# A change to a kernel

A Trainium2 kernel in raw Bass. Each change is traced through the code before it is run; then its result is given, and at the end why.

## The inputs

From the reference program:

~~~python
kernel_name = 'mk_conv_preact_d2_conv_nchw384_34d6cf'
~~~

The reference program's inputs, by name, type and shape:

~~~text
x: float32 [8, 384, 64, 64]
L0_conv_Wq: float32 [384, 384]
L0_conv_bq: float32 [384]
L0_conv_Wk: float32 [384, 384]
L0_conv_bk: float32 [384]
L0_conv_Wv: float32 [384, 384]
L0_conv_bv: float32 [384]
L0_conv_Wfc: float32 [384, 384]
L0_conv_bfc: float32 [384]
L1_conv_fft_filter: float32 [384, 8, 5]
L1_conv_w_in: float32 [384, 384]
L1_conv_w_dw: float32 [384, 1, 3, 3]
L1_conv_w_out: float32 [384, 192]
~~~

## The kernel

This version passes the check below. Parts that the changes do not touch are left out, as marked.

~~~python
import math
import numpy as np
import concourse.bass as bass
from concourse import mybir
from contextlib import ExitStack
B, C, H, W = 8, 384, 64, 64
NTOK = H * W
P = 128
KB = C // P
CHUNK = 512
NCH = NTOK // CHUNK
ROWS = CHUNK // W
TPC = CHUNK // P
NT = NCH * TPC
HEADS, HD = 6, 64
HALF = C // 2
ROT = HALF // 2
GROUP = C // 32
PATCH = 8
HP, WP = H + 2, W + 2
TAPS = 9
# ... lines 22 to 27 stand in the diff
NE = len(EARLY)
ND = NE + len(LATE)
LAST = [(6, 2), (6, 0), (7, 2), (7, 0), (8, 2), (8, 0), (6, 1), (7, 1), (8, 1)]
# ... lines 31 to 34 left out
def rotary_tables():
    inv = (np.float32(1.0) / np.float32(THETA) ** (np.arange(0, HALF, 2, dtype=np.float32) / np.float32(HALF))).astype(np.float32)
    part = np.arange(P)
    rows = (np.arange(NT)[None, :] * (P // W) + part[:, None] // W).astype(np.float32)
# ... lines 39 to 41 left out
    nf = ROT // 2
# ... lines 43 to 91 left out
def build_program(nc, x, wqkv_t, bqk, bv, wfc_t, bfc, filt, w_in_t, w_dw, w_out_t,
# ... lines 93 to 96 left out
    x_v = x.rearrange("b (p k) (c n) -> b p k c n", p=P, n=CHUNK)
    out_v = out.rearrange("b (p k) (c n) -> b p k c n", p=P, n=CHUNK)
    x1_dram = nc.dram_tensor("x1_scratch", (images, C, NTOK), fp32, kind="Internal").ap()
    x1_v = x1_dram.rearrange("b (p k) (c n) -> b p k c n", p=P, n=CHUNK)
    ctx = ExitStack()
    with ctx:
        def sb(name, shape, dt=fp32):
            return ctx.enter_context(nc.sbuf_tensor(name, shape, dt))
        def sem(name):
            return ctx.enter_context(nc.semaphore(name))
        t_cosh = sb("t_cosh", [P, NT, ROT])
        t_sinh = sb("t_sinh", [P, NT, ROT])
        t_csw = sb("t_csw", [P, 2, ROT])
# ... lines 110 to 113 left out
        w_hi = sb("w_hi", [P, KB, 3 * C], fp32r)
        w_lo = sb("w_lo", [P, KB, 3 * C], fp32r)
        qkbias = sb("qkbias", [P, 2 * C])
# ... lines 117 to 124 left out
        g_hi = sb("g_hi", [P, CHUNK], fp32r)
        g_lo = sb("g_lo", [P, CHUNK], fp32r)
        g_half = sb("g_half", [P, CHUNK], fp32r)
        g_top = sb("g_top", [P, CHUNK], fp32r)
# ... lines 129 to 143 left out
        nrm = sb("nrm", [P, TPC * HEADS])
        big = sb("big", [P, KB * HP * WP])
        q_all = big[:, 0:NT * C].rearrange("p (t c) -> p t c", c=C)
        first_x = big[:, 0:KB * NTOK].rearrange("p (c k n) -> p c k n", c=NCH, k=KB)
        filt_img = big[:, :].rearrange("p (k y z) -> p k y z", k=KB, z=WP)
        xr = sb("xr", [P, 2, KB, CHUNK])
        def overlay(*variants):
            made = []
            for variant in variants[:-1]:
                with ExitStack() as inner:
# ... lines 154 to 165 stand in the diff
            [("w_raw", [P, KB, 3 * C], fp32)],
            [("qn", [P, 2, TPC, C], fp32), ("proj", [P, CHUNK], fp32)],
# ... lines 168 to 179 stand in the diff
        s_cst = sem("s_cst")
        s_tab = sem("s_tab")
        s_late = sem("s_late")
# ... lines 183 to 196 left out
        s_lo = sem("s_lo")
        s_xfree = sem("s_xfree")
        s_qkv = sem("s_qkv")
        s_rope = sem("s_rope")
        s_add = sem("s_add")
        s_bias = sem("s_bias")
        s_exp = sem("s_exp")
# ... lines 204 to 215 left out
        s_qt = sem("s_qt")
        s_ql = sem("s_ql")
# ... lines 218 to 232 left out
        s_dw = sem("s_dw")
        s_gel = sem("s_gel")
        s_gate = sem("s_gate")
# ... lines 236 to 241 stand in the diff
                 s_gate: 2, s_gel: 2, s_rest: 2, s_st[0]: 16, s_st[1]: 16}
        def steps(total, body):
            for c in range(total):
                body(c, c // 2, c, c % 2)
        def within(edge, a, b, off=0):
            return edge is None or a <= edge + off < b
        def chunk_of(view, i, c):
            return view[ds(i, 1), :, :, ds(c, 1), :].rearrange("b p k c n -> (b p) k (c n)")
        SPLIT = [(0, HALF, HD ** -0.5), (HALF, 2 * HALF, 1.0), (2 * HALF, 3 * HALF, HD ** -0.5),
# ... lines 251 to 256 stand in the diff
            return ap.rearrange("p (r w s) -> p w r s", r=ROWS, s=16)
        def out_bank(c, m):
            if c == NCH - 1:
# ... lines 260 to 265 left out
        def _(sp):
# ... lines 267 to 272 left out
            sp.dma_start(w_raw[:, 0, C:3 * C], bqk[0:1, :].to_broadcast([P, 2 * C])).then_inc(s_raw, 16)
            sp.dma_start(w_raw[:, :, 0:C], w_in_t.rearrange("(p k) n -> p k n", p=P)).then_inc(s_raw, 16)
            for dst, src in ((t_mats, mats), (t_gavg, gavg), (bfc_c, bfc), (wdw, w_dw),
                             (wout_raw, w_out_t)):
                sp.dma_start(dst[:], src).then_inc(s_cst, 16)
# ... lines 278 to 281 left out
            for c in range(2):
                sp.dma_start(xa[:, c], x_v[0, :, :, c, :]).then_inc(s_xa[c], 16)
            for dst, src in ((t_csw, cs_w), (t_cosh, cos_h), (t_sinh, sin_h)):
                sp.dma_start(dst[:], src).then_inc(s_tab, 16)
            sp.dma_start(bv_bc[:], bv[0:1, :].to_broadcast([P, C])).then_inc(s_late, 16)
# ... lines 287 to 290 left out
            for i in range(images):
# ... lines 292 to 297 left out
                def load_a(c, h, edge, par):
                    wait(s_lo, (i * 16 + c) * 3 + 9)
                    sp.dma_start(xa[:, par], chunk_of(x_v, i, c + 2)).then_inc(s_xa[par], 16)
# ... lines 301 to 315 left out
                def load_c(c, h, par):
                    wait(s_lo, (i * 16 + c + NCH) * 3 + 3)
                    wait(s_st[par], (i * 8 + h + 2) * 16)
                    sp.dma_start(xa[:, par], chunk_of(x1_v, i, c)).then_inc(s_xa[par], 16)
# ... lines 320 to 322 left out
                def part_c(c, h, edge, par):
                    if within(edge, 0, NCH, 2):
                        load_c(c + 2, h + 1, par)
                    if edge in (NCH - 2, NCH - 1) and i + 1 < images:
                        wait(s_lo, (i * 16 + c + (NCH + 2)) * 3 + 3)
                        sp.dma_start(xa[:, par], chunk_of(x_v, i + 1, c - (NCH - 2)))\
# ... lines 329 to 340 left out
        def _(gp):
# ... lines 342 to 347 left out
            def low_part(m, k, par, patches=False):
                gp.wait_ge(s_hi, m * 3 + (k + 1))
                dst, src, hi = x_lo[:, par, k], xa[:, par, k], x_hi[:, par, k].bitcast(fp32)
                if patches:
                    dst, hi = (ap.rearrange("p (w r s) -> p w r s", r=ROWS, s=16) for ap in (dst, hi))
                    src = by_patches(src)
# ... lines 354 to 361 stand in the diff
            for i in range(images):
                rotated_sum(i * NT, 0)
                def part_a(c, h, edge, par):
                    T = (i * 8 + c) * 4
                    for j in range(TPC):
                        if j < KB and within(edge, 0, NCH, 1):
                            low_part(i * 16 + c + 1, j, 1 - par)
# ... lines 369 to 374 stand in the diff
                    n = i * 8 + c
                    gp.wait_ge(s_tp, n * 3 + 3)
                    nc.gpsimd.tensor_tensor(qn[:, par], q_all[:, ds(c * 4, 4), :],
                                            kbc[:, :].unsqueeze(1).to_broadcast([P, TPC, C]), ALU.mult)\
                        .then_inc(s_prod, 1)
# ... lines 380 to 385 stand in the diff
                    gp.sem_inc(s_past, 1)
                    nc.gpsimd.tensor_tensor(qn[:, par, 0:TG].rearrange("p t (h d) -> p (t h) d", d=HD),
                                            q_all[:, ds(c * 4, TG), :].rearrange("p t (h d) -> p (t h) d", d=HD),
                                            nrm[:, 0:TG * HEADS].unsqueeze(2).to_broadcast([P, TG * HEADS, HD]), ALU.mult)\
# ... lines 390 to 395 stand in the diff
                        nc.gpsimd.tensor_tensor(xr[:, 1 - par, 2], xr[:, 1 - par, 2], proj[:, :], ALU.add).then_inc(s_sum, 1)
                steps(NCH, part_b)
                gp.wait_ge(s_xr[1], (i * 12 + 8) * 16)
                gp.wait_ge(s_proj, i * NCH + NCH)
                nc.gpsimd.tensor_tensor(xr[:, 1, 0], xr[:, 1, 0], proj[:, :], ALU.add).then_inc(s_sum, 1)
                gp.wait_ge(s_qn, i * NCH + (NCH + 1))
                gp.sem_inc(s_past, 1)
                gp.wait_ge(s_qnp, i * NCH + (NCH + 1))
                gp.sem_inc(s_past, 1)
                nc.gpsimd.memset(filt_img[:, :, 0:HP:HP - 1, :], 0.0)
                nc.gpsimd.memset(filt_img[:, :, 1:HP - 1, 0:WP:WP - 1], 0.0).then_inc(s_brd, 1)
                gp.wait_ge(s_lo, (i * 16 + NCH + 1) * 3 + 6)
                gp.sem_inc(s_past, 1)
                def add_product(c, q):
                    n = i * 8 + c
                    gp.wait_ge(s_tap, n * POOL_TAPS + (q + 1))
                    if q > 1:
                        gp.wait_ge(s_padd, n * (POOL_TAPS - 1) + (q - 1))
                    nc.gpsimd.tensor_tensor(prod[:, 0], prod[:, 0], prod[:, slot_of(q)], ALU.add).then_inc(s_padd, 1)
                def add_residual(c, loads, par):
                    gp.wait_ge(s_xr[par], loads * 16)
                    gp.wait_ge(s_cproj, i * NPROJ + c + 1)
                    mine = xr[:, par, 2].rearrange("p (a n) -> p a n", a=TPC)
                    nc.gpsimd.tensor_tensor(mine, mine, proj_c, ALU.add).then_inc(s_res, 1)
                def gated_rest(c):
                    n = i * 8 + c
                    gp.wait_ge(s_rnd, n * 2 + 1)
                    nc.gpsimd.tensor_tensor(g_half[:, :], gel[:, 1], g_top[:, :].bitcast(fp32), ALU.subtract).then_inc(s_rest, 1)
                    gp.wait_ge(s_rnd, n * 2 + 2)
# ... lines 425 to 446 left out
        def _(act):
            act.wait_ge(s_init, 1)
            def normalise(s, loads, par):
                act.wait_ge(s_xa[par], loads * 16)
                for k in range(KB):
                    nc.scalar.activation(xa[:, par, k], xa[:, par, k], ACT.Identity, bias=shift[:, s:s + 1],
                                         scale=rstd[:, s:s + 1]).then_inc(s_nrm, 1)
            def high_part(m, par, patches=False):
                act.wait_ge(s_xfree, m + 1)
                for k in range(KB):
                    act.wait_ge(s_nrm, m * 3 + (k + 1))
                    dst, src = x_hi[:, par, k], xa[:, par, k]
                    if patches:
                        dst, src = dst.rearrange("p (w r s) -> p w r s", r=ROWS, s=16), by_patches(src)
# ... lines 461 to 467 stand in the diff
                act.wait_ge(s_qkv, T * 3 + 3)
                act.wait_ge(s_kv, T + 1)
# ... lines 470 to 476 stand in the diff
            group_root(0)
            high_part(0, 0)
            for i in range(images):
# ... lines 480 to 482 left out
                tile_a(i * NT, 0)
                def part_a(c, h, edge, par):
                    T = (i * 8 + c) * 4
                    for j in range(TPC):
                        if j == 0 and within(edge, 0, NCH, 1):
                            high_part(i * 16 + c + 1, 1 - par)
# ... lines 489 to 494 stand in the diff
                nc.scalar.activation(kv_t[:, :, :], bank[1][:, 0:C].rearrange("p (k n) -> p k n", k=KB), ACT.Copy)\
                    .then_inc(s_ka, 1)
# ... lines 497 to 502 stand in the diff
                    for j in range(KB):
                        if j == KB - 1 and c > 0:
                            act.wait_ge(s_out, (i * 16 + c) * 3 + 6)
                            act.wait_ge(s_sum, i * NCH + (c - 1))
# ... lines 507 to 513 stand in the diff
                nc.scalar.activation(proj[:, :], bank[5][:, :], ACT.Identity, bias=bfc_c[:, 0:1]).then_inc(s_proj, 1)
                group_root(i + 1)
                def copy_t(T, p2):
                    act.wait_ge(s_tm, T + 1)
                    act.wait_ge(s_dft, T + 1)
                    nc.scalar.activation(tb[:, p2], bank[p2][:, 0:C], ACT.Copy).then_inc(s_t, 1)
                def copy_img(T, c, j):
                    act.wait_ge(s_inv, T + 3)
                    dst = filt_img[:, :, ds(c * ROWS + 1, ROWS), 1 + 16 * j:17 + 16 * j]
                    src = bank[INVB][:, 0:C].rearrange("p (k r s) -> p k r s", k=KB, s=16)
                    nc.scalar.activation(dst, src, ACT.Copy).then_inc(s_img, 1)
# ... lines 525 to 531 left out
                def round_gated(c):
# ... lines 533 to 535 left out
                    nc.scalar.activation(g_top[HD:P, :], gel[HD:P, 1], ACT.Copy)
                    nc.scalar.activation(gel[0:HD, 1].bitcast(fp32r), gel[HD:P, 1], ACT.Copy).then_inc(s_rnd, 1)
                    act.wait_ge(s_gate, n * 2 + 4)
                    nc.scalar.activation(g_hi[:, :], gel[:, 0], ACT.Copy).then_inc(s_rnd, 1)
                def product(c, q, first=False):
# ... lines 541 to 547 left out
                    nc.scalar.activation(prod[:, slot_of(q)].rearrange("p (r s) -> p r s", s=W),
                                         filt_img[:, 2, ds(c * ROWS + q // 3, ROWS), q % 3:q % 3 + W], ACT.Copy,
# ... lines 550 to 555 left out
                def part_c(c, h, edge, par):
# ... lines 557 to 563 left out
                    if 3 <= c <= NCH:
                        act.wait_ge(s_out, (i * 16 + c - 3 + NCH) * 3 + 9)
                        act.wait_ge(s_res, (i * 16 + c - 3 + NCH) * 3 + 6)
                        nc.scalar.activation(proj_c, bank[OUTB][:, :].rearrange("p (a n) -> p a n", a=TPC), ACT.Copy)\
# ... lines 568 to 601 left out
        def _(dve):
# ... lines 603 to 612 left out
            def split(hi, lo, raw, scale):
                link(nc.vector.tensor_scalar(hi, raw, scale, None, ALU.mult))
                return nc.vector.scalar_tensor_tensor(lo, raw, scale, hi.bitcast(fp32), ALU.mult, ALU.subtract)
            for a, b, scale in SPLIT:
                ins = split(w_hi[:, :, a:b], w_lo[:, :, a:b], w_raw[:, :, a:b], scale)
# ... lines 618 to 629 left out
            nc.vector.tensor_scalar(wout_lo[HD:P, 1], wout_hi[HD:P, 1].bitcast(fp32), 0.0, None, ALU.mult)
            for a, b, scale in SPLIT[:4]:
                ins = nc.vector.tensor_scalar(qkbias[:, a:b], w_raw[:, 0, C + a:C + b], scale, None, ALU.mult)
# ... lines 633 to 639 left out
            def group_norm(f):
# ... lines 641 to 652 left out
                nxt(nc.vector.tensor_tensor(dev[:, :, :], mv[:, :, :, 0], pm.unsqueeze(2).to_broadcast([P, 2, KB]),
                                            ALU.subtract), 2)
                nxt(nc.vector.tensor_tensor(devsq[:, :, :], dev[:, :, :], dev[:, :, :], ALU.mult), 3)
                nxt(nc.vector.tensor_tensor(dev[:, :, :], devsq[:, :, :], mv[:, :, :, 1], ALU.add), 4)
                dve.wait_ge(s_gp, f * 2 + 2)
                nxt(nc.vector.tensor_scalar(gvar[:, :], pm, GN_EPS, None, ALU.add), 5)
                dve.wait_ge(s_ga, f + 1)
                nxt(nc.vector.reciprocal(rstd[:, :], gstd[:, :]), 6)
                nxt(nc.vector.tensor_tensor(newt[:, :], rstd[:, :], rstd[:, :], ALU.mult), 7)
                nxt(nc.vector.tensor_tensor(newt[:, :], newt[:, :], gvar[:, :], ALU.mult), 8)
                nxt(nc.vector.tensor_scalar(newt[:, :], newt[:, :], -0.5, 1.5, ALU.mult, ALU.add), 9)
                nxt(nc.vector.tensor_tensor(rstd[:, :], rstd[:, :], newt[:, :], ALU.mult), 10)
                nxt(nc.vector.scalar_tensor_tensor(shift[:, :], gmean[:, :], -1.0, rstd[:, :], ALU.mult, ALU.mult), 11)
            x_moments(0)
            group_norm(0)
            def convolution_constants():
                for k in range(PE_BLOCKS):
                    for q in range(PE_LAST[k]):
                        nc.vector.tensor_scalar(tapdiag[:, sum(PE_LAST[:k]) + q], ident, wdw[:, k, q:q + 1], None, ALU.mult)
                dve.wait_ge(s_filter, 1)
                nc.vector.tensor_copy(fsel[:], bank[6][:, 0:C]).then_inc(s_split, 1)
            def normalise(s, loads, par):
                dve.wait_ge(s_xa[par], loads * 16)
                for k in range(KB):
                    nc.vector.tensor_scalar(xa[:, par, k], xa[:, par, k], gmean[:, s:s + 1],
                                            rstd[:, s:s + 1], ALU.subtract, ALU.mult).then_inc(s_nrm, 1)
            def rope(T, tile, p2):
                wide = [P, 2, ROT, 2]
                dve.wait_ge(s_elu, T + 1)
# ... lines 682 to 687 stand in the diff
                    nc.vector.tensor_tensor(qk, qk, qkbias[:, b * C:(b + 1) * C], ALU.add).then_inc(s_bias, 1)
                for b in range(2):
                    dve.wait_ge(s_bias, T * 2 + (b + 1))
                    src = bank[ABANK[p2][b]][:, 0:C].rearrange("p (s f r) -> p s f r", s=2, r=2)
                    for dst, tab in zip((t1, t2), tabs[b]):
                        ins = nc.vector.tensor_tensor(dst[:, p2, b].rearrange("p s (f r) -> p s f r", r=2), src,
                                                      tab.unsqueeze(1).unsqueeze(3).to_broadcast(wide), ALU.mult)
                ins.then_inc(s_rope, 1)
            def elu(T, tile, p2):
                dve.wait_ge(s_exp, T * 2 + 2)
                dve.wait_ge(s_kv, T + 1)
# ... lines 699 to 706 stand in the diff
            rope(0, 0, 0)
            for i in range(images):
                def part_a(c, h, edge, par):
# ... lines 710 to 712 left out
                    for j in range(TPC):
                        if j > 0:
                            if j == 1:
                                dve.wait_ge(s_xr[par], (i * 12 + 1 + h) * 16)
                            ins = nc.vector.bn_stats(bn_x[:, j - 1, ds(c, 1), :].rearrange("p c s -> p (c s)"), xr[:, par, j - 1])
                            if j == KB:
# ... lines 719 to 730 stand in the diff
                ins.then_inc(s_kd, 1)
                dve.wait_ge(s_late, 32)
                for j in range(KB):
                    ins = nc.vector.scalar_tensor_tensor(kvfix[:, j], bv_bc[:, j * P:(j + 1) * P], ksum[:, j:j + 1],
                                                         kvp[:, j, 0:P], ALU.mult, ALU.add)
                ins.then_inc(s_kd, 1)
# ... lines 737 to 742 stand in the diff
                    dve.wait_ge(s_prod, n + 1)
                    dve.wait_ge(s_qn, n + 1)
                    dve.wait_ge(s_qnp, n + 1)
                    nc.vector.tensor_reduce(nrm[:, :], by_head, AX.X, ALU.add).then_inc(s_nd, 1)
                    dve.wait_ge(s_nd, n * 3 + 1)
                    nc.vector.tensor_scalar(nrm[:, :], nrm[:, :], NORM_EPS, None, ALU.add).then_inc(s_nd, 1)
                    dve.wait_ge(s_nd, n * 3 + 2)
                    nc.vector.reciprocal(nrm[:, :], nrm[:, :]).then_inc(s_nd, 1)
                def divide_q(c, par):
# ... lines 752 to 754 left out
                    nc.vector.tensor_tensor(by_head[:, TG * HEADS:],
                                            q_all[:, ds(c * 4 + TG, TPC - TG), :].rearrange("p t (h d) -> p (t h) d", d=HD),
                                            nrm[:, TG * HEADS:].unsqueeze(2).to_broadcast([P, (TPC - TG) * HEADS, HD]),
                                            ALU.mult).then_inc(s_qn, 1)
# ... lines 759 to 765 stand in the diff
                    for m in blocks:
                        dve.wait_ge(s_out, r * 3 + (m + 7))
                        ps = bank[2 + 3 * par + m if bias else out_bank(r - i * 16 - NCH, m)][:, :]
                        if bias:
                            ins = nc.vector.scalar_tensor_tensor(xr[:, par, m], ps, bfc_c[:, m:m + 1], xr[:, par, m],
                                                                 ALU.add, ALU.add)
                        else:
                            ins = nc.vector.tensor_tensor(xr[:, par, m], ps, xr[:, par, m], ALU.add)
                        ins.then_inc(s_res, KB - m if m == blocks[-1] and len(blocks) > 1 else inc)
                dve.wait_ge(s_ka, i * 5 + 1)
# ... lines 776 to 784 stand in the diff
                        .then_inc(s_mlo, 1)
                low_q(0, 0, (0, 1))
                def part_b(c, h, edge, par):
                    r, more = (i * 16 + c) * 3, c + 1 < NCH
                    if c == NCH - 1:
                        x_moments(i + 1)
                    if more:
                        denominators(c + 1, 1 - par)
# ... lines 793 to 803 stand in the diff
                        dve.wait_ge(s_sum, i * NCH + c)
                        nc.vector.bn_stats(bn_x1[:, 2, c - 1, :], xr[:, 1 - par, 2]).then_inc(s_x1s, 1)
                    if c == NCH:
                        residual(i * 16 + c - 1, i * 12 + 4 + h + par, 1 - par, True, blocks=(1,), inc=2)
# ... lines 808 to 811 left out
                        residual(i * 16 + c - 1, i * 12 + 4 + h + par, 1 - par, True, blocks=(2,))
# ... lines 813 to 816 left out
                def times_filter(T, p2):
                    dve.wait_ge(s_dft, T + 3)
                    dve.wait_ge(s_inv, T + 1)
                    nc.vector.tensor_tensor(gb[:, p2], bank[DFTB][:, 0:C], fsel[:, :], ALU.mult).then_inc(s_f, 1)
                ORDER = [(dy, dx) for dy in (-1, 0, 1) for dx in (-1, 0, 1)]
                def tap(c, q, k, last=False):
# ... lines 823 to 825 left out
                    dst = bank[ACCB[k]][:, :].rearrange("p (r s) -> p r s", s=W)
                    so_far = dst
# ... lines 828 to 836 left out
                    nc.vector.scalar_tensor_tensor(dst, src, wdw[:, k, q:q + 1], so_far, ALU.mult, ALU.add)\
                        .then_inc(s_dw, 1)
                def gate_narrow(c, last):
# ... lines 840 to 842 left out
                    nc.vector.tensor_tensor(gel[HD:P, 1], gel[HD:P, 1], bank[ACCB[2]][HD:P, :], ALU.mult).then_inc(s_gate, 1)
                def gate_wide(c, last):
# ... lines 845 to 847 left out
                    nc.vector.tensor_tensor(gel[:, 0], gel[:, 0], bank[ACCB[1]][:, :], ALU.mult).then_inc(s_gate, 1)
                normalise(1, i * 8 + 5, 0)
                for k in range(KB):
                    dve.wait_ge(s_hi, (i * 16 + NCH) * 3 + (k + 1))
                    nc.vector.tensor_tensor(x_lo[:, 0, k].rearrange("p (w r s) -> p w r s", r=ROWS, s=16), by_patches(xa[:, 0, k]),
                                            x_hi[:, 0, k].bitcast(fp32).rearrange("p (w r s) -> p w r s", r=ROWS, s=16),
                                            ALU.subtract).then_inc(s_lo, 1)
                normalise(1, i * 8 + 5, 1)
                dve.wait_ge(s_brd, i + 1)
                def part_c(c, h, edge, par):
# ... lines 858 to 864 left out
                    if last:
# ... lines 866 to 873 left out
                        if i + 1 < images:
                            rope((i + 1) * NT, 0, 0)
# ... lines 876 to 922 left out
        def _(pe):
# ... lines 924 to 926 left out
            def keep_warm(n, free):
                for _ in range(n):
                    nc.tensor.matmul(bank[free][:, :], win_hi[:, 0, 0:P], w_hi[:, 0, 0:CHUNK], start=True, stop=True)
            def group_avg(f, n_warm=0, free=0):
                for step, (wait, src) in enumerate(((1, lambda k: mv[:, :, k, 0]), (4, lambda k: dev[:, :, k]))):
                    if step == 1:
                        keep_warm(n_warm, free)
# ... lines 934 to 939 left out
            def split_product(dst, hi, lo, whi, wlo, m=None):
                for k in range(KB):
                    if m is not None:
                        pe.wait_ge(s_hi, m * 3 + (k + 1))
                    nc.tensor.matmul(dst, hi(k), whi(k), start=(k == 0), stop=False)
                    nc.tensor.matmul(dst, hi(k), wlo(k), start=False, stop=False)
                for k in range(KB):
                    if m is not None:
                        pe.wait_ge(s_lo, m * 3 + (k + 7))
                    ins = nc.tensor.matmul(dst, lo(k), whi(k), start=False, stop=(k == KB - 1))
                return ins
            def project(T, m, par, j, blocks=range(3)):
                p2 = j % 2
# ... lines 953 to 958 stand in the diff
                    ins = split_product(dst, lambda k: x_hi[:, par, k, tok], lambda k: x_lo[:, par, k, tok],
# ... lines 960 to 965 stand in the diff
                p2 = j % 2
                for k in range(KB):
                    ins = nc.tensor.matmul(bank[KVB][:, k * (P + 1):(k + 1) * (P + 1)], kt[:, p2, k * P:(k + 1) * P],
                                           vt[:, p2, k, :], start=(first and k == 0), stop=last, skip_group_check=True)
                    if frees and k == 0:
                        ins.then_inc(s_xfree, 1)
                ins.then_inc(s_kv, 1)
            for j in range(2):
                project(j, 0, 0, j)
            for i in range(images):
                def part_a(c, h, edge, par):
                    T = (i * 8 + c) * 4
                    first = edge == 0
                    m = i * 16 + c
                    project(T + 2, m, par, 2)
                    if first:
# ... lines 982 to 1010 stand in the diff
                    for j in blocks:
                        pe.wait_ge(s_ql, n * 3 + (j + 1))
# ... lines 1013 to 1021 stand in the diff
                def out_high(c, par, m):
                    r, n = (i * 16 + c) * 3, i * 8 + c
                    if m < 2 or c < 2:
                        pe.wait_ge(s_res, r + ((1, 3, 3)[m] if c >= 2 else m + 1))
                    else:
                        pe.wait_ge(s_proj, i * NCH + (c - 1))
                    for j in range(KB):
# ... lines 1029 to 1035 stand in the diff
                        if m == 0:
                            pe.wait_ge(s_ql, (i * 8 + c) * 3 + (j + 3))
                        ins = nc.tensor.matmul(bank[2 + 3 * par + m][:, :], mout_hi[:, j, m * P:(m + 1) * P], qt_lo[:, par, j],
                                               start=False, stop=(j == KB - 1))
# ... lines 1040 to 1053 left out
                keep_warm(14, 0)
                group_avg(i + 1, 2, 0)
                keep_warm(7, 0)
                pe.wait_ge(s_split, 3)
                pe.wait_ge(s_res, i * 48 + (3 * NCH + 6))
                def t_tile(T, m, par, j):
                    p2 = j % 2
                    pe.wait_ge(s_t, T + 1)
                    pix = slice(j * P, (j + 1) * P)
                    split_product(bank[p2][:, 0:C], lambda k: x_hi[:, par, k, pix], lambda k: x_lo[:, par, k, pix],
                                  lambda k: win_hi[:, k], lambda k: win_lo[:, k], m if j == 0 else None).then_inc(s_tm, 1)
                def dft_tile(T, j):
                    p2 = j % 2
                    pe.wait_ge(s_t, T + 3)
                    pe.wait_ge(s_f, T + 2)
                    nc.tensor.matmul(bank[DFTB][:, 0:C], phi, tb[:, p2], start=True, stop=True).then_inc(s_dft, 1)
                def inverse_tile(T, j, frees=False):
                    p2 = j % 2
                    pe.wait_ge(s_f, T + 3)
                    pe.wait_ge(s_img, T + 2)
                    for k in range(KB):
                        ins = nc.tensor.matmul(bank[INVB][:, k * P:(k + 1) * P], gb[:, p2, k * P:(k + 1) * P], phi_t,
                                               start=True, stop=True)
                        if frees and k == 0:
                            ins.then_inc(s_xfree, 1)
                    ins.then_inc(s_inv, 1)
                def out_block(c, m):
                    pe.wait_ge(s_rest, (i * 8 + c) * 2 + 4)
                    pe.wait_ge(s_res, (i * 16 + c + NCH) * 3 + (m + 6 if c < NCH - 2 else 5 + max(m, 1)))
                    dst = bank[out_bank(c, m)][:, :]
                    cols = slice(m * P, (m + 1) * P)
                    nc.tensor.matmul(dst, wout_hi[:, 0, cols], g_hi[:, :], start=True, stop=False)
                    nc.tensor.matmul(dst, wout_lo[:, 0, cols], g_hi[:, :], start=False, stop=False)
                    nc.tensor.matmul(dst, wout_hi[:, 0, cols], g_lo[:, :], start=False, stop=False)
                    nc.tensor.matmul(dst, wout_hi[:, 1, cols], g_half[:, :], start=False, stop=False)
                    nc.tensor.matmul(dst, wout_lo[:, 1, cols], g_half[:, :], start=False, stop=True).then_inc(s_out, 1)
# ... lines 1090 to 1101 left out
                def part_c(c, h, edge, par):
# ... lines 1103 to 1107 left out
                    if edge == NCH:
                        pe.wait_ge(s_img, (i + 1) * NT + 2)
                        pe.wait_ge(s_f, (i + 1) * NT + 2)
                        pe.wait_ge(s_t, (i + 1) * NT + 2)
                        if i + 1 < images:
                            project((i + 1) * NT, (i + 1) * 16, 0, 0)
# ... lines 1114 to 1117 left out
                    if last:
                        for b in range(2):
                            pe.wait_ge(s_res, (i * 16 + c + NCH - 2) * 3 + (b + 5))
                            if i + 1 < images:
                                project((i + 1) * NT + 1, (i + 1) * 16, 0, 1, (b,))
                        for b in range(KB):
                            out_block(c - 2, b)
                        if i + 1 < images:
                            project((i + 1) * NT + 1, (i + 1) * 16, 0, 1, (2,))
# ... lines 1127 to 1140 left out
                    inverse_tile(T + 1, 1, frees=True)
# ... lines 1142 to 1151 left out
def kernel(x, L0_conv_Wq, L0_conv_bq, L0_conv_Wk, L0_conv_bk, L0_conv_Wv, L0_conv_bv, L0_conv_Wfc, L0_conv_bfc,
# ... lines 1153 to 1164 left out
    arrays = {
        "x": a(x).reshape(images, C, NTOK),
        "wqkv_t": np.concatenate([wq[:, :HALF], wk[:, :HALF], wq[:, HALF:], wk[:, HALF:], wv], axis=1),
        "bqk": np.concatenate([bq[:HALF], bk[:HALF], bq[HALF:], bk[HALF:]])[None],
# ... lines 1169 to 1184 left out
~~~

## The check

Each version is built for the chip and then run in the instruction-level simulator with its race detector on. The run must end, and the outputs must be finite and agree with the reference within bounds. A version can fail by a data race, a semaphore race, a deadlock, NaN or inf, wrong values, a read of memory that it has not written, or a refusal by the build. The simulator fills memory that was never written with NaN and refuses most reads of bytes that still belong to an earlier tile. The race detector takes semaphore waits and drains, with what follows from them, as order. Queue order serves between TensorE's matmuls and transposes, except in the row-tile case below; on another engine it does not order a compute instruction's write after an earlier compute instruction's read, whatever the distance. It also counts as data races, when nothing orders them, two engines on one PSUM bank and 32-partition quadrant, reads included; two matmuls from different row tiles of one tiling mode into one bank and quadrant; and two Pool instructions in which different Q7 cores both read or both write the same 16 partitions, the cores being counted from each operand's start partition. A wait on an engine's compute instruction covers its earlier compute instructions. Most reads of SBUF or PSUM bytes last written under another tensor's name are refused, padding included.

## Change 1, to the kernel above

~~~diff
--- before.py
+++ after.py
@@ -22,6 +22,7 @@
 PE_TAPS, PE_BLOCKS = 1, 2
 PE_LAST = (6, 6)
 POOL_TAPS = 6
+NLATE = 3
 NPROJ = NCH - 2
 EARLY = [(1, 0), (2, 0), (1, 1), (3, 0), (2, 1), (4, 0), (3, 1), (5, 0), (4, 1), (5, 1)]
 LATE = [(6, 2), (6, 0), (7, 2), (7, 0), (8, 2), (8, 0), (6, 1), (7, 1), (8, 1)]
@@ -154,12 +155,13 @@
                     made.append([inner.enter_context(nc.sbuf_tensor(n, s, d)) for n, s, d in variant])
             made.append([sb(n, s, d) for n, s, d in variants[-1]])
             return made
-        (kbc, mout_hi, mout_lo, qt_hi), (x_hi, x_lo) = overlay(
-            [("kbc", [P, C], fp32), ("mout_hi", [P, KB, C], fp32r), ("mout_lo", [P, KB, C], fp32r),
-             ("qt_hi", [P, 2, KB, CHUNK], fp32r)],
+        (kbc, mout_hi, qt_hi0, mout_lo, _, qt_hi1), (x_hi, x_lo) = overlay(
+            [("kbc", [P, C], fp32), ("mout_hi", [P, KB, C], fp32r), ("qt_hi0", [P, KB, CHUNK], fp32r),
+             ("mout_lo", [P, KB, C], fp32r), ("unused_a", [P, C], fp32), ("qt_hi1", [P, KB, CHUNK], fp32r)],
             [("x_hi", [P, 2, KB, CHUNK], fp32r), ("x_lo", [P, 2, KB, CHUNK], fp32r)])
-        (kvfix, kdiag, kv_t), (qt_lo, ), (xa, ) = overlay(
-            [("kvfix", [P, KB, P], fp32), ("kdiag", [P, KB, P], fp32), ("kv_t", [P, KB, P], fp32)],
+        (kvfix, kdiag, kv_t, _, u1, u2), (qt_lo, ), (xa, ) = overlay(
+            [("kvfix", [P, KB, P], fp32), ("kdiag", [P, KB, P], fp32), ("kv_t", [P, KB, P], fp32),
+             ("unused_b", [P, C], fp32), ("u1", [P, 2, 2, HALF], fp32), ("u2", [P, 2, 2, HALF], fp32)],
             [("qt_lo", [P, 2, KB, CHUNK], fp32r)],
             [("xa", [P, 2, KB, CHUNK], fp32)])
         (w_raw, ), (qn, proj), (t1, t2, kt), (tb, gb, prod, gel) = overlay(
@@ -168,12 +170,14 @@
             [("t1", [P, 2, 2, 2, HALF], fp32), ("t2", [P, 2, 2, 2, HALF], fp32), ("kt", [P, 2, C], fp32)],
             [("tb", [P, 2, C], fp32), ("gb", [P, 2, C], fp32), ("prod", [P, 4, CHUNK], fp32),
              ("gel", [P, 2, CHUNK], fp32)])
+        qt_hi = (qt_hi0, qt_hi1)
         wout_raw = w_raw[:, 2, C:3 * C].rearrange("p (a n) -> p a n", a=2)
         vt = sb("vt", [P, 2, KB, P + 1])
         proj_c = vt[:, :, :, 0:P].rearrange("p a k n -> p (a k) n")[:, 0:TPC, :]
         bank = [ctx.enter_context(nc.psum_tensor(f"bank{j}", [P, 512], fp32)) for j in range(8)]
         KVB, EXPB = 6, 5
         ABANK = ((0, 1, 2), (3, 4, 7))
+        QBANK = (4, 5, 7)
         DFTB, INVB, OUTB = 2, 3, 4
         ACCB = (6, 7, 5)
         s_init = sem("s_init")
@@ -236,6 +240,12 @@
         s_rnd = sem("s_rnd")
         s_rest = sem("s_rest")
         s_cproj = sem("s_cproj")
+        s_lproj = sem("s_lproj")
+        s_lbias = sem("s_lbias")
+        s_lrope = sem("s_lrope")
+        s_ladd = sem("s_ladd")
+        s_lexp = sem("s_lexp")
+        s_lelu = sem("s_lelu")
         s_past = sem("s_past")
         AHEAD = {s_lo: 6, s_xfree: 2, s_rope: 2, s_v: 2, s_kv: 2, s_tp: 6, s_ql: 2, s_qnp: 1, s_res: 6, s_t: 2,
                  s_dft: 2, s_f: 2, s_inv: 2, s_img: 2, s_x1s: 2, s_out: 6, s_elu: 2, s_qn: 1,
@@ -251,6 +261,10 @@
                  (3 * HALF, 4 * HALF, 1.0), (4 * HALF, 6 * HALF, 1.0)]
         TG = 2
         NCST = 6
+        def is_late(T):
+            return T % NT >= NT - NLATE
+        def by_part(ap, s):
+            return ap.rearrange("p (b s f) -> p b s f", b=2, s=2)[:, :, s, :]
         def slot_of(q):
             return q if q < 4 else q - 3
         def by_patches(ap):
@@ -354,8 +368,12 @@
                 nc.gpsimd.tensor_tensor(dst, src, hi, ALU.subtract).then_inc(s_lo, 1)
             def rotated_sum(T, p2):
                 gp.wait_ge(s_rope, T + 3)
-                a = t1[:, p2].rearrange("p b s (t f) -> p (b s) t f", t=2)
-                b = t2[:, p2].rearrange("p b s (t f) -> p (b s) t f", t=2)
+                if is_late(T):
+                    a = t1[:, p2, :, 1].rearrange("p b (t f) -> p b t f", t=2)
+                    b = t2[:, p2, :, 1].rearrange("p b (t f) -> p b t f", t=2)
+                else:
+                    a = t1[:, p2].rearrange("p b s (t f) -> p (b s) t f", t=2)
+                    b = t2[:, p2].rearrange("p b s (t f) -> p (b s) t f", t=2)
                 nc.gpsimd.tensor_tensor(a, a, b[:, :, ::-1, :], ALU.add).then_inc(s_add, 1)
             for k in range(KB):
                 low_part(0, k, 0)
@@ -369,6 +387,12 @@
                         if j < TPC - 1 or within(edge, 0, NCH, 1):
                             rotated_sum(T + j + 1, (j + 1) % 2)
                 steps(NCH, part_a)
+                def late_sum(u):
+                    gp.wait_ge(s_lrope, i * NLATE + u + 1)
+                    a = u1[:, u % 2].rearrange("p b (t f) -> p b t f", t=2)
+                    b = u2[:, u % 2].rearrange("p b (t f) -> p b t f", t=2)
+                    nc.gpsimd.tensor_tensor(a, a, b[:, :, ::-1, :], ALU.add).then_inc(s_ladd, 1)
+                late_sum(0)
                 gp.wait_ge(s_ka, i * 5 + 1)
                 gp.sem_inc(s_past, 1)
                 def times_ksum(c, par):
@@ -380,6 +404,7 @@
                 gp.wait_ge(s_tp, i * NCH * 3 + 3)
                 nc.gpsimd.tensor_tensor(qn[:, 0, 0:TG], q_all[:, 0:TG, :],
                                         kbc[:, :].unsqueeze(1).to_broadcast([P, TG, C]), ALU.mult).then_inc(s_prod, 1)
+                late_sum(1)
                 def part_b(c, h, edge, par):
                     n = i * 8 + c
                     gp.wait_ge(s_nd, n * 3 + 3)
@@ -390,6 +415,8 @@
                         .then_inc(s_qnp, 1)
                     if within(edge, 0, NCH, 1):
                         times_ksum(c + 1, 1 - par)
+                    if c == 0:
+                        late_sum(2)
                     if c > 0:
                         gp.wait_ge(s_xr[1 - par], (i * 12 + 5 + (c - 1) // 2) * 16)
                         gp.wait_ge(s_proj, i * NCH + c)
@@ -461,7 +488,8 @@
                     nc.scalar.activation(dst, src, ACT.Copy).then_inc(s_hi, 1)
             def tile_a(T, p2):
                 act.wait_ge(s_add, T + 1)
-                nc.scalar.activation(t2[:, p2, :, 0], t1[:, p2, :, 0], ACT.Exp)
+                if not is_late(T):
+                    nc.scalar.activation(t2[:, p2, :, 0], t1[:, p2, :, 0], ACT.Exp)
                 act.wait_ge(s_elu, T + 2)
                 nc.scalar.activation(bank[EXPB][:, 0:C].rearrange("p (b f) -> p b f", b=2), t1[:, p2, :, 1], ACT.Exp)\
                     .then_inc(s_exp, 1)
@@ -470,7 +498,10 @@
                 nc.scalar.activation(vt[:, p2, :, 0:P], bank[ABANK[p2][2]][:, 0:C].rearrange("p (k n) -> p k n", k=KB),
                                      ACT.Copy).then_inc(s_v, 1)
                 act.wait_ge(s_exp, T * 2 + 1)
-                nc.scalar.activation(t1[:, p2], t1[:, p2], ACT.Relu).then_inc(s_exp, 1)
+                if is_late(T):
+                    nc.scalar.activation(t1[:, p2, :, 1], t1[:, p2, :, 1], ACT.Relu).then_inc(s_exp, 1)
+                else:
+                    nc.scalar.activation(t1[:, p2], t1[:, p2], ACT.Relu).then_inc(s_exp, 1)
             def group_root(f):
                 act.wait_ge(s_gs, f * 11 + 5)
                 nc.scalar.activation(gstd[:, :], gvar[:, :], ACT.Sqrt).then_inc(s_ga, 1)
@@ -489,6 +520,12 @@
                         if j < TPC - 1 or within(edge, 0, NCH, 1):
                             tile_a(T + j + 1, (j + 1) % 2)
                 steps(NCH, part_a)
+                def late_exp(u):
+                    act.wait_ge(s_ladd, i * NLATE + u + 1)
+                    nc.scalar.activation(u2[:, u % 2], u1[:, u % 2], ACT.Exp).then_inc(s_lexp, 1)
+                    act.wait_ge(s_lexp, (i * NLATE + u) * 2 + 1)
+                    nc.scalar.activation(u1[:, u % 2], u1[:, u % 2], ACT.Relu).then_inc(s_lexp, 1)
+                late_exp(0)
                 act.wait_ge(s_kp, i * 5 + 1)
                 nc.scalar.activation(kbc[:, :], bank[0][:, 0:C], ACT.Copy).then_inc(s_ka, 1)
                 act.wait_ge(s_kp, i * 5 + 2)
@@ -497,6 +534,7 @@
                 for j in range(KB):
                     act.wait_ge(s_kp, i * 5 + 3 + j)
                     nc.scalar.activation(mout_hi[:, j], bank[2 + j][:, 0:C], ACT.Copy).then_inc(s_ka, 1)
+                late_exp(1)
                 def part_b(c, h, edge, par):
                     n = i * 8 + c
                     act.wait_ge(s_out, (i * 16 + c) * 3 + 3)
@@ -507,7 +545,9 @@
                             nc.scalar.activation(proj[:, :], bank[4 + 3 * (1 - par)][:, :], ACT.Identity,
                                                  bias=bfc_c[:, 2:3]).then_inc(s_proj, 1)
                         act.wait_ge(s_tp, n * 3 + (j + 7))
-                        nc.scalar.activation(qt_hi[:, par, j], bank[(par + j) % 2][:, :], ACT.Copy).then_inc(s_qt, 1)
+                        nc.scalar.activation(qt_hi[par][:, j], bank[(par + j) % 2][:, :], ACT.Copy).then_inc(s_qt, 1)
+                    if c == 0:
+                        late_exp(2)
                 steps(NCH, part_b)
                 act.wait_ge(s_out, (i * 16 + NCH) * 3 + 4)
                 act.wait_ge(s_sum, i * NCH + NCH - 1)
@@ -682,6 +722,18 @@
                 tabs = [(t_cosh[:, ds(tile, 1), :].rearrange("p a f -> p (a f)"),
                          t_sinh[:, ds(tile, 1), :].rearrange("p a f -> p (a f)")),
                         (t_csw[:, 0, :], t_csw[:, 1, :])]
+                if is_late(T):
+                    dve.wait_ge(s_qkv, T * 3 + 2)
+                    keys = bank[ABANK[p2][0]][:, 0:C].rearrange("p (b f) -> p b f", b=2)
+                    nc.vector.tensor_tensor(keys, keys, by_part(qkbias[:, :], 1), ALU.add).then_inc(s_bias, 2)
+                    dve.wait_ge(s_bias, T * 2 + 2)
+                    for b in range(2):
+                        for dst, tab in zip((t1, t2), tabs[b]):
+                            ins = nc.vector.tensor_tensor(dst[:, p2, b, 1].rearrange("p (f r) -> p f r", r=2),
+                                                          keys[:, b].rearrange("p (f r) -> p f r", r=2),
+                                                          tab.unsqueeze(2).to_broadcast([P, ROT, 2]), ALU.mult)
+                    ins.then_inc(s_rope, 1)
+                    return
                 for b in range(2):
                     dve.wait_ge(s_qkv, T * 3 + (b + 1))
                     qk = bank[ABANK[p2][b]][:, 0:C]
@@ -699,8 +751,29 @@
                 qdst = q_all[:, ds(tile, 1), :].rearrange("p a (b f) -> p (a b) f", b=2)
                 kexp = bank[EXPB][:, 0:C].rearrange("p (b f) -> p b f", b=2)
                 kdst = kt[:, p2].rearrange("p (b f) -> p b f", b=2)
-                nc.vector.scalar_tensor_tensor(qdst, t2[:, p2, :, 0], 1.0, t1[:, p2, :, 0], ALU.min, ALU.add)
+                if not is_late(T):
+                    nc.vector.scalar_tensor_tensor(qdst, t2[:, p2, :, 0], 1.0, t1[:, p2, :, 0], ALU.min, ALU.add)
                 nc.vector.scalar_tensor_tensor(kdst, kexp, 1.0, t1[:, p2, :, 1], ALU.min, ALU.add).then_inc(s_elu, 1)
+            def late_bias(i, u):
+                dve.wait_ge(s_lproj, i * NLATE + u + 1)
+                q = bank[QBANK[u]][:, 0:C].rearrange("p (b f) -> p b f", b=2)
+                nc.vector.tensor_tensor(q, q, by_part(qkbias[:, :], 0), ALU.add).then_inc(s_lbias, 1)
+            def late_rope(i, u, halves=(0, 1)):
+                dve.wait_ge(s_lbias, i * NLATE + u + 1)
+                dve.wait_ge(s_lelu, max(i * NLATE + u - 1, 0))
+                tile = NT - NLATE + u
+                tabs = [(t_cosh[:, tile, :], t_sinh[:, tile, :]), (t_csw[:, 0, :], t_csw[:, 1, :])]
+                for b in halves:
+                    for dst, tab in zip((u1, u2), tabs[b]):
+                        ins = nc.vector.tensor_tensor(dst[:, u % 2, b].rearrange("p (f r) -> p f r", r=2),
+                                                      bank[QBANK[u]][:, b * HALF:(b + 1) * HALF].rearrange("p (f r) -> p f r", r=2),
+                                                      tab.unsqueeze(2).to_broadcast([P, ROT, 2]), ALU.mult)
+                if halves[-1] == 1:
+                    ins.then_inc(s_lrope, 1)
+            def late_elu(i, u):
+                dve.wait_ge(s_lexp, (i * NLATE + u) * 2 + 2)
+                qdst = q_all[:, NT - NLATE + u, :].rearrange("p (b f) -> p b f", b=2)
+                nc.vector.scalar_tensor_tensor(qdst, u2[:, u % 2], 1.0, u1[:, u % 2], ALU.min, ALU.add).then_inc(s_lelu, 1)
             normalise(0, 1, 0)
             convolution_constants()
             dve.wait_ge(s_tab, 48)
@@ -719,12 +792,16 @@
                                 ins.then_inc(s_stat, 1)
                         if j < TPC - 1 or within(edge, 0, NCH, 1):
                             rope(T + j + 1, c * 4 + (j + 1), (j + 1) % 2)
+                        else:
+                            dve.wait_ge(s_lo, (i * 16 + NCH) * 3 + 6)
+                            late_bias(i, 0)
+                            late_rope(i, 0, (0,))
                         elu(T + j, c * 4 + j, j % 2)
                 steps(NCH, part_a)
+                late_rope(i, 0, (1,))
                 kvp = bank[KVB][:, 0:KB * (P + 1)].rearrange("p (k n) -> p k n", k=KB)
                 dve.wait_ge(s_kv, i * NT + (NT + 2))
                 nc.vector.tensor_copy(ksum[:, :], kvp[:, :, P]).then_inc(s_kd, 1)
-                dve.wait_ge(s_lo, (i * 16 + NCH) * 3 + 6)
                 dve.wait_ge(s_kd, i * 5 + 1)
                 for j in range(KB):
                     ins = nc.vector.tensor_scalar(kdiag[:, j], ident, ksum[:, j:j + 1], None, ALU.mult)
@@ -737,6 +814,8 @@
                 dve.wait_ge(s_kd, i * 5 + 3)
                 nc.vector.tensor_tensor(kvfix[:, :, :], kvfix[:, :, :], headmask.unsqueeze(1).to_broadcast([P, KB, P]),
                                         ALU.mult).then_inc(s_kd, 1)
+                late_elu(i, 0)
+                late_bias(i, 1)
                 def denominators(c, par):
                     n = i * 8 + c
                     by_head = qn[:, par].rearrange("p t (h d) -> p (t h) d", d=HD)
@@ -759,7 +838,7 @@
                 def low_q(c, par, blocks=range(KB)):
                     for j in blocks:
                         dve.wait_ge(s_qt, (i * 8 + c) * 3 + (j + 1))
-                        nc.vector.tensor_tensor(qt_lo[:, par, j], bank[(par + j) % 2][:, :], qt_hi[:, par, j].bitcast(fp32),
+                        nc.vector.tensor_tensor(qt_lo[:, par, j], bank[(par + j) % 2][:, :], qt_hi[par][:, j].bitcast(fp32),
                                                 ALU.subtract).then_inc(s_ql, 1)
                 def residual(r, loads, par, bias, blocks=(0, 1, 2), inc=1):
                     dve.wait_ge(s_xr[par], loads * 16)
@@ -776,9 +855,12 @@
                 dve.wait_ge(s_elu, i * NT + (NT + 2))
                 nc.vector.tensor_tensor(qn[:, 0, TG:TPC], q_all[:, TG:TPC, :],
                                         bank[0][:, 0:C].unsqueeze(1).to_broadcast([P, TPC - TG, C]), ALU.mult).then_inc(s_kd, 1)
+                late_rope(i, 1)
                 dve.wait_ge(s_kd, i * 5 + 5)
                 denominators(0, 0)
                 divide_q(0, 0)
+                late_bias(i, 2)
+                late_rope(i, 2)
                 for j in range(KB):
                     dve.wait_ge(s_ka, i * 5 + 3 + j)
                     nc.vector.tensor_tensor(mout_lo[:, j], bank[2 + j][:, 0:C], mout_hi[:, j].bitcast(fp32), ALU.subtract)\
@@ -793,11 +875,16 @@
                         divide_q(c + 1, 1 - par)
                     if c < NCH:
                         low_q(c, par, (2,))
+                    if c == 0:
+                        late_elu(i, 1)
+                        late_elu(i, 2)
                     if 1 <= c < NCH:
                         residual(i * 16 + c - 1, i * 12 + 4 + h + par, 1 - par, True, blocks=(0, 1))
                         for k in range(2):
                             dve.wait_ge(s_res, r + (4, 6)[k])
                             nc.vector.bn_stats(bn_x1[:, k, c - 1, :], xr[:, 1 - par, k])
+                    if c == 0:
+                        dve.wait_ge(s_lelu, (i + 1) * NLATE)
                     if more:
                         low_q(c + 1, 1 - par, (0, 1))
                     if 1 <= c < NCH:
@@ -953,6 +1040,11 @@
                 pe.wait_ge(s_rope, T + 1)
                 pe.wait_ge(s_v, T + 1)
                 tok = slice(j * P, (j + 1) * P)
+                if is_late(T):
+                    split_product(bank[ABANK[p2][0]][:, 0:C], lambda k: x_hi[:, par, k, tok], lambda k: x_lo[:, par, k, tok],
+                                  lambda k: by_part(w_hi[:, k, 0:2 * C], 1), lambda k: by_part(w_lo[:, k, 0:2 * C], 1))\
+                        .then_inc(s_qkv, 2)
+                    blocks = (2,)
                 for b in blocks:
                     dst = bank[ABANK[p2][b]][:, 0:C]
                     cols = slice(b * C, (b + 1) * C)
@@ -960,6 +1052,11 @@
                                         lambda k: w_hi[:, k, cols], lambda k: w_lo[:, k, cols],
                                         m if j == 0 and b == 0 else None)
                     ins.then_inc(s_qkv, 1)
+            def late_project(u, par):
+                tok = slice((TPC - NLATE + u) * P, (TPC - NLATE + u + 1) * P)
+                split_product(bank[QBANK[u]][:, 0:C], lambda k: x_hi[:, par, k, tok], lambda k: x_lo[:, par, k, tok],
+                              lambda k: by_part(w_hi[:, k, 0:2 * C], 0), lambda k: by_part(w_lo[:, k, 0:2 * C], 0))\
+                    .then_inc(s_lproj, 1)
             def add_kv(T, j, first=False, last=False, frees=False):
                 pe.wait_ge(s_elu, T + 3)
                 pe.wait_ge(s_v, T + 3)
@@ -982,29 +1079,29 @@
                         pe.wait_ge(s_res, i * 48 + 6)
                     add_kv(T, 0, first=first)
                     project(T + 3, m, par, 3)
-                    add_kv(T + 1, 1, frees=True)
+                    add_kv(T + 1, 1, frees=(edge < NCH - 1))
                     if within(edge, 0, NCH, 1):
                         project(T + 4, m + 1, 1 - par, 0)
+                    if edge == NCH - 1:
+                        late_project(0, par)
                     add_kv(T + 2, 2)
                     if within(edge, 0, NCH, 1):
                         project(T + 5, m + 1, 1 - par, 1)
-                    if edge == NCH - 1:
-                        keep_warm(6, 0)
                     add_kv(T + 3, 3, last=(edge == NCH - 1))
                 steps(NCH, part_a)
-                keep_warm(4, 5)
+                late_project(1, 1)
                 pe.wait_ge(s_kd, i * 5 + 2)
                 nc.tensor.matmul(bank[0][:, 0:C], ones_r[:, :].bitcast(fp32), kdiag[:, :, :], start=True, stop=True).then_inc(s_kp, 1)
-                keep_warm(2, 5)
                 pe.wait_ge(s_kd, i * 5 + 4)
                 for j in range(KB):
                     ins = nc.tensor.transpose(bank[1][:, j * P:(j + 1) * P], kvfix[:, j], ident)
                 ins.then_inc(s_kp, 1)
+                late_project(2, 1)
                 pe.wait_ge(s_ka, i * 5 + 2)
                 pe.wait_ge(s_late, 32)
                 for j in range(KB):
                     nc.tensor.matmul(bank[2 + j][:, 0:C], kv_t[:, j], wfc[:, j], start=True, stop=True).then_inc(s_kp, 1)
-                def transpose_q(c, par, blocks=range(KB)):
+                def transpose_q(c, par, blocks=range(KB), frees=False):
                     n = i * 8 + c
                     pe.wait_ge(s_qn, n + 2)
                     pe.wait_ge(s_qnp, n + 2)
@@ -1013,9 +1110,12 @@
                         for u in range(TPC):
                             ins = nc.tensor.transpose(bank[(par + j) % 2][:, u * P:(u + 1) * P],
                                                       qn[:, par, u, j * P:(j + 1) * P], ident)
+                            if frees and j == 0 and u == 0:
+                                ins.then_inc(s_xfree, 1)
                         ins.then_inc(s_tp, 1)
-                keep_warm(10, 5)
-                transpose_q(0, 0)
+                pe.wait_ge(s_lrope, i * NLATE + 2)
+                keep_warm(8, 5)
+                transpose_q(0, 0, frees=True)
                 pe.wait_ge(s_ka, i * 5 + 5)
                 pe.wait_ge(s_mlo, i * 3 + 3)
                 pe.sem_inc(s_past, 1)
@@ -1029,7 +1129,7 @@
                         if m == 0:
                             pe.wait_ge(s_qt, n * 3 + (j + 1))
                         for w in (mout_hi, mout_lo):
-                            nc.tensor.matmul(bank[2 + 3 * par + m][:, :], w[:, j, m * P:(m + 1) * P], qt_hi[:, par, j],
+                            nc.tensor.matmul(bank[2 + 3 * par + m][:, :], w[:, j, m * P:(m + 1) * P], qt_hi[par][:, j],
                                              start=(j == 0 and w is mout_hi), stop=False)
                 def out_low(c, par, m):
                     for j in range(KB):
~~~

### Trace

1. Hunks in order.
- NLATE=3.
- Overlays: qt_hi is split into qt_hi0/qt_hi1; unused_a, unused_b, u1 and u2 are added; qt_hi becomes a tuple.
- QBANK=(4,5,7); six new semaphores; is_late and by_part.
- Pool: rotated_sum does keys only for late tiles; late_sum(0..2) added.
- Activation: tile_a is keys only when late; late_exp(0..2) added; qt_hi[par][:, j].
- Vector: rope and elu have late forms; late_bias, late_rope, late_elu added; the s_lo wait moves earlier; s_lelu wait before low_q(1).
- TensorE: project has a late form; late_project(0..2); an s_xfree increment moves to the first transpose; warm-ups removed, or fenced by s_lrope.

2. Layout in bytes per partition. x_hi is 2*3*512*4 = 12288, 6144 per half. kbc 1536 + mout_hi 4608 = 6144 is x_hi[0]; qt_hi0 6144 is x_hi[1]. mout_lo 4608 + unused_a 1536 is x_lo[0]; qt_hi1 is x_lo[1]. In the second group kvfix, kdiag, kv_t, unused_b are 4*1536 = 6144 = xa[0]; u1 3072 + u2 3072 = xa[1]. Each variant equals its last variant (24576 and 12288), so nothing spills onto a neighbour and the space does not grow.

3. Late tiles are 29, 30, 31, that is j=1,2,3 of chunk 7, par=1. late_project(u) takes token block TPC-3+u = 1+u, and late_elu writes q_all tile 29+u: they agree. It reads x_hi[1] and x_lo[1]. Does anything overwrite those before u=2 is done? kbc, mout_hi, mout_lo go to the par 0 halves. qt_hi0 is written in part_b c=0 after s_tp n*3+7, which with 6 ahead means the first transpose block, behind late_project(2) on TensorE. qt_hi1 comes a chunk later. Closed.

4. Weights. Columns are [q half0, k half0, q half1, k half1]; `(b s f)` with s=1 gives both key halves, s=0 both query halves, 384 columns in all, matching bank[:, 0:C]. qkbias has the same order and is already scaled. The late form omits m, but late j is never 0 and tile 28 has already waited on s_hi and s_lo for m=7.

5. Counts. A late project adds 2 to s_qkv, then 1 for v: 3 in total; rope waits T*3+2, tile_a T*3+3. s_bias gets 2 at once and T*2+2 is waited. s_rope, s_add, s_elu get one each, s_exp two. The query half of t1/t2 is left untouched, and no late reader takes it: the sum, Exp, Relu and elu all use index 1.

6. Banks. late_project(0) writes bank 4, last used by tile 27; project(29) waited s_rope 30, i.e. 28 ropes, so tile 27 is read out. late_project(1) writes bank 5, the exp bank; add_kv(31) before it waited s_elu T+3 = 34, i.e. 32 elus. late_project(2) writes bank 7, which held tile 31's v; the same add_kv waited s_v to 32 copies. Keys for tiles 29 to 31 use banks 3, 0, 3, disjoint from 4.

7. Later writers. Bank 4 is written by the mout matmul j=2 after s_ka 2, which follows s_kp 2, s_kd 4, and so late_rope(0,(1,)) on Vector. keep_warm(8,5) comes after `pe.wait_ge(s_lrope, i * NLATE + 2)`, late_rope(1)'s increment. Bank 7 is written at chunk 1, m=2. Its own wait on s_res is already met, so is late_rope(2) finished? Chunk 1, m=0 waits s_qt 4, and Activation issues that copy after late_exp(2), which waits s_ladd 3, which waits s_lrope 3. TensorE queue order carries it to m=2.

8. u1 over xa[1]. The first write is late_rope(i,0,(0,)) in c=7, j=3, after s_lo (i*16+8)*3+6, i.e. all 24 low parts of m = i*16 to i*16+7; each low part waited its s_hi, so both readers are finished. Closed.

9. Slots. u=0 and u=2 share slot 0; late_rope(2) waits s_lelu i*3+1, the elu of u=0. For u=0 of the next image the wait i*3-1 covers only two of the three elus, but Vector already waited for all three in part_b c=0. Chain within a slot: rope, s_lrope, Pool add, s_ladd, Exp, s_lexp odd, Relu, s_lexp even, elu. Every write after a read is fenced, and u1/u2 are fully written in both b halves before the Pool add.

10. Cycle test. Vector's late_bias(0) precedes elu(31); TensorE issues late_project(0) after add_kv(29) and before add_kv(30), needing only elu 29. late_bias(1) needs late_project(1), which needs elu(31), already issued. late_elu(0) needs Pool late_sum(0) and Activation late_exp(0), both before their waits on later work. late_bias(2) needs late_project(2), behind s_kd 4 only. TensorE's s_lrope 2 wait needs late_rope(1), whose earlier wait is s_ka 1.

11. late_elu(2) needs late_exp(2), behind the chunk 0 copy j=2, behind transpose j=2; bank 0 is freed by low_q(0,0,(0,1)), issued earlier. late_sum(2) is behind times_ksum(1), whose s_tp threshold 6 is met by the head start. No cycle.

12. s_xfree. Part_a now gives 7 per image and `transpose_q(0, 0, frees=True)` the eighth, after the final late_project; the total for each image is unchanged. high_part for chunk 8 also depends on the new group norm, far past the last mout and qt_hi reads.

13. Readers of late q_all. times_ksum(7) on Pool waits s_tp 24, i.e. 18 blocks, chunk 5's transposes; those waited chunk 5's s_qn, issued on Vector after late_elu(2). divide_q(7) is behind Vector's own s_lelu wait.

14. Operands. Each new Vector op has at most one PSUM input; Pool ops touch only SBUF; the 4-byte writes to PSUM are legal. Broadcast shapes [P,96,2] match both sides. qt_hi[par][:, j] is [P,512] everywhere used.

15. Weighing: no failing place found. The riskiest new access is bank 7 at chunk 1, m=2, closed by the s_qt wait through late_exp(2) and s_lrope; next is u1 over xa[1], closed by the moved s_lo wait. Left-out SP waits for xa loads remain a small doubt, though qt_lo occupied those bytes later than u1 does. The forecast is a pass.

Verdict before the run: it passes the check (chance of passing: 88 in 100).

### Result

The version passed the check. It also gave the right result on a Trainium2 chip.

## Why change 1 passed

A near version failed with a data race:

~~~text
RaceCondition: Single-core race (core 0)
WRITE(qt_lo) without proper synchronization with prior op READ(u1) which is DVE instruction #415, but this WRITE is only synchronized with DVE instructions through #413.
Prior Instruction I-12975 : DVE TensorScalarPtr wait:S[s_lexp]>=6 out=[dt.float32@big_set+11904:[[13068, 128], [1, 384]]] in=[dt.float32@u2_set:[[768, 128], [1, 384]], 1, dt.float32@u1_set:[[768, 128], [1, 384]]] op0=AluOpType.min reverse0=False op1=AluOpType.add reverse1=False apply_transpose=False is_tensor_scalar_addr=False is_scalar_tensor_tensor=True is_tensor_tensor_scan=False negate_second_output=False  update:S[s_lelu]++1
[cut]
~~~

From that version to this one:

~~~diff
--- before.py
+++ after.py
@@ -884,4 +884,6 @@
                             dve.wait_ge(s_res, r + (4, 6)[k])
                             nc.vector.bn_stats(bn_x1[:, k, c - 1, :], xr[:, 1 - par, k])
+                    if c == 0:
+                        dve.wait_ge(s_lelu, (i + 1) * NLATE)
                     if more:
                         low_q(c + 1, 1 - par, (0, 1))
~~~

`u1` lies in the second half of the overlay that `qt_lo` and `xa` also use, so `qt_lo[:, 1]` covers its bytes. The last reader of `u1` is `late_elu(i, 2)`. The next writer is `low_q(c + 1, 1 - par, (0, 1))` at c = 0, also on Vector. The line between them is `dve.wait_ge(s_lelu, (i + 1) * NLATE)`, which is 3 for the first image and is reached only when all three late elus have finished.

The near version lacks just that wait. Its prior read waits for `s_lexp` >= 6, which is (0+2)*2+2, and writes at `big_set+11904`, which is 31*384, so it is `late_elu(0, 2)`. The message names the write only as `qt_lo`; it is likely block 0 of `low_q(1, 1, ...)`, over slot 0 of `u1`. The `s_qt` wait before that write follows `late_exp(2)`, which does not wait for the elu. That fits "only synchronized with DVE instructions through #413" against a read at #415.

The deciding rule is in the check's text and is confirmed by the message: outside TensorE, queue order does not order a compute instruction's write after an earlier compute instruction's read. The Trainium skill's Vector engine page measures a stale same-engine read after a write, but does not measure this order. The near version on a chip: not run.

The trace in hindsight. The forecast was right. Step 1 lists the `s_lelu` wait before `low_q(1)`; step 8 looks only at the first write of `u1` over `xa[1]` and does not name `low_q(1,1)` as the later writer of `qt_lo[1]`. Step 9 adds the slot reuse across images. Step 15 ranks bank 7 and the `s_lo` wait as the riskiest places and does not name this one, where the near version broke. The result settles the doubt in step 15 about the left-out SP loads into `xa`, as far as the simulated run reaches. Step 12's reliance on the next group norm rested partly on left-out lines.

To carry over. When new scratch tensors are overlaid on a buffer that the same non-TensorE engine writes later, look before the first overwrite for a drain of that engine or a semaphore wait that covers the last reader, on its own increment or on that of a later compute instruction of the engine; program order and waits on earlier stages do not cover that reader under this checker.
